# A change to a kernel

A Trainium2 kernel in raw Bass. Each change is traced through the code before it is run; then its result is given, and at the end why.

## The inputs

From the reference program:

~~~python
kernel_name = 'mk_sandwich_d2_jaxref_r8_7ec8b8'
~~~

The reference program's inputs, by name, type and shape:

~~~text
L0_attn_x: float32 [16, 256, 128]
L0_attn_in_proj_w: float32 [128, 512]
L0_attn_conv_w: float32 [256, 4]
L0_attn_conv_b: float32 [256]
L0_attn_x_proj_w: float32 [256, 40]
L0_attn_dt_proj_w: float32 [8, 256]
L0_attn_dt_proj_b: float32 [256]
L0_attn_A_log: float32 [256, 16]
L0_attn_D_param: float32 [256]
L0_attn_out_proj_w: float32 [256, 128]
L0_ffn_wq: float32 [128, 128]
L0_ffn_bq: float32 [128]
L0_ffn_wk: float32 [128, 128]
L0_ffn_bk: float32 [128]
L0_ffn_wv: float32 [128, 128]
L0_ffn_bv: float32 [128]
L0_ffn_wo: float32 [128, 128]
L0_ffn_bo: float32 [128]
L0_ffn_ln1_g: float32 [128]
L0_ffn_ln1_b: float32 [128]
L0_ffn_ln2_g: float32 [128]
L0_ffn_ln2_b: float32 [128]
L0_ffn_wr: float32 [128, 8]
L0_ffn_w1: float32 [8, 128, 512]
L0_ffn_b1: float32 [8, 512]
L0_ffn_w2: float32 [8, 512, 128]
L0_ffn_b2: float32 [8, 128]
L1_attn_W_qkv: float32 [128, 384]
L1_attn_b_qkv: float32 [384]
L1_attn_W_out: float32 [128, 128]
L1_attn_b_out: float32 [128]
L1_ffn_wqkv: float32 [2, 128, 1536]
L1_ffn_q_scale: float32 [2, 64]
L1_ffn_k_scale: float32 [2, 64]
L1_ffn_wo: float32 [2, 512, 128]
L1_ffn_ln_g: float32 [2, 128]
L1_ffn_ln_b: float32 [2, 128]
L1_ffn_w1: float32 [2, 128, 682]
L1_ffn_b1: float32 [2, 682]
L1_ffn_w2: float32 [2, 341, 128]
L1_ffn_b2: float32 [2, 128]
~~~

## The kernel

This version passes the check below. Parts that the changes do not touch are left out, as marked.

~~~python
from contextlib import ExitStack
import numpy as np
import concourse.bass as bass
from concourse import mybir
F32 = mybir.dt.float32
BF16 = mybir.dt.bfloat16
I32, U32 = mybir.dt.int32, mybir.dt.uint32
ALU = mybir.AluOpType
ACT = mybir.ActivationFunctionType
AX = mybir.AxisListType
P = 128
NB, T, C = 16, 256, 128
NTOK = NB * T
EPS = 1e-5
ROW, NOWHERE = C + 1, 1.0e6
NE, CAP, PIVOT = 8, NTOK // 4, NTOK
LIST, NPAIR, FILL = 2 * NTOK, 2 * NTOK, 8
NFILL = 2 * CAP // (P * FILL)
def at_least(eng, sem, value):
    if not isinstance(value, int) or value > 0:
        eng.wait_ge(sem, value)
class Steps:
    def __init__(self, eng, sem, per=0):
        self.eng, self.sem, self.per, self.n, self.base = eng, sem, per, 0, 0
# ... lines 25 to 39 left out
    def ps(self, name, shape=(P, 512), dt=F32):
        return self.ctx.enter_context(self.nc.psum_tensor(f"{self.tag}_ps_{name}", list(shape), dt))
    def sem(self, name):
        self.sems.append(self.ctx.enter_context(self.nc.semaphore(f"{self.tag}_{name}")))
        return self.sems[-1]
# ... lines 45 to 56 left out
    bc = xp[:, :, 8:40]
    sel = np.zeros((96, 32, P), np.float32)
# ... lines 59 to 168 left out
def phase_mamba(nc, w, x_dram, x1_dram, slot_dram, y_dram):
    NG, GT, NCH, SQ = 8, 512, 4, 2
    NS, H, KC = 16, 2, 4
    AHEAD, B_AHEAD = 2, 2
    xv = x_dram.rearrange("(g c p) n -> g p c n", c=NCH, p=P)
    ov = x1_dram.rearrange("(g c p) n -> g p c n", c=NCH, p=P)
    with ExitStack() as ctx:
        m = Arena(nc, ctx, "m")
        ident = m.sb("ident", [P, P])
        in_w = m.sb("in_w", [P, 512])
        convb = m.sb("convb", [P, 256, KC])
        conv_w = m.sb("conv_w", [P, KC, 256])
        conv_b = m.sb("conv_b", [P, H])
        xp_w = m.sb("xp_w", [P, H, 104])
        dt_w = m.sb("dt_w", [P, 256])
        dt_b = m.sb("dt_b", [P, H])
        a_neg = m.sb("a_neg", [P, H, NS])
        d_col = m.sb("d_col", [P, H])
        d_diag = m.sb("d_diag", [P, H, P])
        out_w = m.sb("out_w", [P, H, C])
        sel = m.sb("sel", [96, 32, P], BF16)
        mhalf = m.sb("mhalf", [P, NCH])
        xt = m.sb("xt", [P, NG, NCH, C])
        void = m.sb("void", [P, FILL, ROW])
# ... lines 193 to 203 left out
        bc = [m.sb(f"bc{i}", [96, GT], BF16) for i in range(2)]
# ... lines 205 to 209 left out
        above = m.sb("above", [P, H, GT])
# ... lines 211 to 214 left out
        hs = [m.sb(f"hs{i}", [P, H, GT]) for i in range(2)]
        prod = [m.sb(f"prod{i}", [P, H, GT]) for i in range(2)]
        yg = m.sb("yg", [P, H, GT])
# ... lines 218 to 221 left out
        onmean, shift_out = m.sb("onmean", [P, NCH]), m.sb("shift_out", [P, NCH])
# ... lines 223 to 233 stand in the diff
        w_ready, a_exp = m.sem("w_ready"), m.sem("a_exp")
        var_ready, rstd_ready, xn_ready = m.sem("var_ready"), m.sem("rstd_ready"), m.sem("xn_ready")
        xT_ps, xT_sb, u_mm, u_sb = m.sem("xT_ps"), m.sem("xT_sb"), m.sem("u_mm"), m.sem("u_sb")
        bc_mm, bc_hi, rest_rd, bc_rd = m.sem("bc_mm"), m.sem("bc_hi"), m.sem("rest_rd"), m.sem("bc_rd")
        dt_mm, ln_sb, dt_rd, dtu_rd = m.sem("dt_mm"), m.sem("ln_sb"), m.sem("dt_rd"), m.sem("dtu_rd")
        be_mm, bo_mm, cc_mm, b_sb, da_rd = m.sem("be_mm"), m.sem("bo_mm"), m.sem("cc_mm"), m.sem("b_sb"), m.sem("da_rd")
        bue_rd = m.sem("bue_rd")
        bu_rd, scanned, prod_rd, y_acc = m.sem("bu_rd"), m.sem("scanned"), m.sem("prod_rd"), m.sem("y_acc")
        y_mm, yg_rd, out_mm = m.sem("y_mm"), m.sem("yg_rd"), m.sem("out_mm")
        ovar_ready, orstd_ready, on_rd = m.sem("ovar_ready"), m.sem("orstd_ready"), m.sem("on_rd")
# ... lines 244 to 256 stand in the diff
                                 (sel[:, :, :], w["sel"])):
                    sp.dma_start(dst, src).then_inc(w_in, 16)
# ... lines 259 to 267 stand in the diff
                yv = y_dram.rearrange("(i p r) n -> i p r n", p=P, r=FILL)
                sp.wait_ge(void_rd, 1)
                for e in range(NE):
                    sv = lists[e][PIVOT - CAP:PIVOT + CAP].rearrange("(i p r) n -> i p r n", p=P, r=FILL)
                    for i in range(NFILL):
# ... lines 273 to 279 stand in the diff
                for p in range(2):
                    sp.wait_ge(x1_out[p], 16 * NG // 2)
# ... lines 282 to 288 stand in the diff
                    nc.gpsimd.tensor_tensor(rstd[:, :], ve[:, :], mhalf[:, :], ALU.pow).then_inc(in_rstd, 1)
                    pool.wait_ge(in_rstd, g + 1)
                    nc.gpsimd.tensor_tensor(shift_in[:, :], nmean[:, :], rstd[:, :], ALU.mult).then_inc(rstd_ready, 1)
                def post_rstd(g):
                    pool.wait_ge(ovar_ready, g + 1)
                    at_least(pool, on_act, g)
                    nc.gpsimd.tensor_tensor(orstd[:, :], ove[:, :], mhalf[:, :], ALU.pow).then_inc(out_rstd, 1)
                    pool.wait_ge(out_rstd, g + 1)
                    nc.gpsimd.tensor_tensor(shift_out[:, :], onmean[:, :], orstd[:, :], ALU.mult).then_inc(orstd_ready, 1)
                def step(g, p, s):
                    n = g * NS + s
                    if s == 1:
                        pool.wait_ge(dtu_rd, g + 1)
                    pool.wait_ge(b_sb, (NS // 2) * g + s // 2 + 1)
                    at_least(pool, scanned, n - 1)
                    b2 = bsb[s // 2 % 4][:, :].unsqueeze(1).to_broadcast([P, H, GT])
                    nc.gpsimd.tensor_tensor(bu[s % 4][:, :, :], dtu[p][:, :, :], b2, ALU.mult).then_inc(bu_rd, 1)
# ... lines 306 to 334 stand in the diff
                def inner(g, p, j, taps=range(KC)):
                    bank = pr[(j + 1) % 2]
# ... lines 337 to 343 stand in the diff
                                  start=True, stop=True).then_inc(u_mm, 1)
                        return
                    for k in taps:
                        last = pe.matmul(bank2, conv_w[:, k, j * P:(j + 1) * P], xnT[:, :, k:k + T],
                                         start=(k == 0), stop=(k == KC - 1))
                    if KC - 1 in taps:
                        last.then_inc(u_mm, 1)
                def project(g, p):
                    pe.wait_ge(u_sb, 4 * g + 3)
                    for h in range(H):
                        last = pe.matmul(pr[1][0:104, :], xp_w[:, h, :], u[p][:, h, :], start=(h == 0), stop=(h == 1))
                    last.then_inc(bc_mm, 1)
                def step_size(g, p, h):
                    if h == 0:
                        pe.wait_ge(u_sb, 4 * g + 4)
                        pe.wait_ge(bc_hi, 2 * g + 2)
                    else:
                        pe.wait_ge(rest_rd, g + 1)
                    pe.matmul(pr[h][:, :], dt_w[96:104, h * P:(h + 1) * P], dtr[96:104, :],
                              start=True, stop=True).then_inc(dt_mm, 1)
                def b_row(g, p, s):
                    i = (NS // 2) * g + s // 2
                    if s == 0:
                        pe.wait_ge(bc_rd, g + 1)
                    if s % 2 == 0:
                        at_least(pe, bue_rd, i)
                        pe.matmul(b_ps[0][:, :], sel[:, s, :], bc[p][:, :], start=True, stop=True).then_inc(be_mm, 1)
                    else:
                        at_least(pe, b_sb, i)
# ... lines 373 to 380 stand in the diff
                    if s == 0:
                        at_least(pe, yg_rd, g)
                    for h in range(H):
                        last = pe.matmul(y_ps[h][:, :], ident[:, :], prod[s % 2][:, h, :], start=(s == 0), stop=False)
                    last.then_inc(y_acc, 1)
                def add_skip(g, p):
                    for h in range(H):
                        last = pe.matmul(y_ps[h][:, :], d_diag[:, h, :], u[p][:, h, :], start=False, stop=True)
# ... lines 389 to 449 stand in the diff
                    at_least(act, xT_ps, g)
                    for c in range(NCH):
                        last = nc.scalar.activation(xn[:, c, :], xt[:, g, c, :], ACT.Identity,
                                                    bias=shift_in[:, c:c + 1], scale=rstd[:, c:c + 1])
                    last.then_inc(xn_ready, 1)
                def post_norm(g):
                    act.wait_ge(orstd_ready, g + 1)
                    at_least(act, on_rd, g)
                    for c in range(NCH):
                        last = nc.scalar.activation(on[:, c, :], po[:, c * P:(c + 1) * P], ACT.Identity,
                                                    bias=shift_out[:, c:c + 1], scale=orstd[:, c:c + 1])
                    last.then_inc(on_act, 1)
                def bc_mid(g, p):
                    act.wait_ge(rest_rd, g + 1)
# ... lines 464 to 468 left out
                def copy_xT(g):
                    pool_view = pr[0][:, :].rearrange("p (q t) -> p q t", q=SQ)
                    act.wait_ge(xT_ps, g + 1)
                    at_least(act, u_mm, 4 * g)
                    nc.scalar.copy(xnT[:, :, KC - 1:], pool_view).then_inc(xT_sb, 1)
                def silu(g, p, j):
# ... lines 475 to 478 left out
                    if j < 2:
                        nc.scalar.activation(u[p][:, j, :], bank, ACT.Silu, bias=conv_b[:, j:j + 1]).then_inc(u_sb, 1)
# ... lines 481 to 484 left out
                def bc_high(g, p):
                    act.wait_ge(bc_mm, g + 1)
                    at_least(act, cc_mm, NS * (g - 1))
                    nc.scalar.copy(bc[p][:, :], pr[1][0:96, :]).then_inc(bc_hi, 1)
                    at_least(act, dt_mm, 2 * g)
                    nc.scalar.copy(dtr[96:104, :], pr[1][96:104, :]).then_inc(bc_hi, 1)
                def softplus(g, p):
                    own.turn(g)
                    for h in range(H):
                        act.wait_ge(dt_mm, 2 * g + h + 1)
# ... lines 495 to 501 stand in the diff
                    nc.scalar.activation(lnp[:, :, :], e_abs[:, :, :], ACT.Ln, bias=1.0).then_inc(ln_sb, 1)
                def b_copy(g, p, s):
                    if s % 2 == 1:
                        i = (NS // 2) * g + s // 2
# ... lines 506 to 508 left out
                def decay(g, p, s, h):
                    n = g * NS + s
                    if s == 0:
                        act.wait_ge(dt_rd, 2 * g + h + 1)
# ... lines 513 to 585 stand in the diff
                    for c in range(NCH):
                        pre_own.mark(dve.bn_stats(stat[:, c, :], xt[:, g, c, :]))
# ... lines 588 to 594 left out
                def split(g, p):
                    dve.wait_ge(bc_hi, 2 * g + 2)
                    dve.tensor_tensor(rest[:, :], pr[1][0:96, :], bc[p][:, :], ALU.subtract).then_inc(rest_rd, 1)
# ... lines 598 to 601 left out
                def step_size(g, p):
                    dve.wait_ge(ln_sb, g + 1)
                    at_least(dve, da_rd, 2 * NS * (g - 1))
                    dve.tensor_tensor(dt[p][:, :, :, :].rearrange("p h q t -> p h (q t)"), above[:, :, :], lnp[:, :, :],
                                      ALU.add).then_inc(dt_rd, 2)
                    dve.wait_ge(dt_rd, 2 * g + 2)
                    at_least(dve, bu_rd, NS // 2 * (g - 1))
                    dve.tensor_tensor(dtu[p][:, :, :], dt[p][:, :, :, :].rearrange("p h q t -> p h (q t)"),
                                      u[p][:, :, :], ALU.mult).then_inc(dtu_rd, 1)
# ... lines 611 to 619 left out
                def scan(g, p, s):
# ... lines 621 to 624 left out
                    at_least(dve, prod_rd, n - 1)
# ... lines 626 to 628 left out
                def times_c(g, p, s):
                    n = g * NS + s
# ... lines 631 to 637 stand in the diff
                    at_least(dve, out_mm, g)
                    dve.tensor_tensor(yg[:, 0, :], y_ps[0][:, :], gz[p][:, 0, :], ALU.mult)
                    dve.tensor_tensor(yg[:, 1, :], y_ps[1][:, :], gz[p][:, 1, :], ALU.mult).then_inc(yg_rd, 1)
                def post_stats(g):
                    post_own.turn(g)
                    dve.wait_ge(out_mm, g + 1)
                    for c in range(NCH):
                        post_own.mark(dve.bn_stats(ostat[:, c, :], po[:, c * P:(c + 1) * P]))
# ... lines 646 to 652 left out
                def post_add(g, p, n):
                    dve.wait_ge(on_act, g + 1)
                    at_least(dve, x1_out[p], n)
                    dve.tensor_tensor(xo[p][:, :, :], on[:, :, :], xt[:, g, :, :], ALU.add).then_inc(on_rd, 1)
                def body(g, p, first=False, last=0):
                    for k in range(NS // 2):
                        if last < 2:
                            if k == 5:
# ... lines 661 to 678 stand in the diff
                        elif last < 2:
# ... lines 680 to 697 stand in the diff
        m.clear_semaphores()
def phase_attention(nc, w, x1_dram, xa_dram, slot_dram, routes, placed):
    NH, HD, G, J, HP = 16, 8, 4, 4, 32
    NCH = T // P
    PIECES, LEAD = 4, 6
    MBANK = (1, 1, 1, 0)
    with ExitStack() as ctx:
        m = Arena(nc, ctx, "a")
        ident = m.sb("ident", [P, P])
# ... lines 707 to 712 left out
        mhalf = m.sb("mhalf", [P, NCH])
# ... lines 714 to 740 left out
        mask, before, place = (m.sb(n, [P, NCH, 2, NE]) for n in ("mask", "before", "place"))
# ... lines 742 to 751 left out
        w_in, scaled, w_ready = m.sem("w_in"), m.sem("scaled"), m.sem("w_ready")
        x_in = [m.sem(f"x_in{i}") for i in range(PIECES)]
# ... lines 754 to 769 left out
        with nc.Block() as block:
            @block.sync
            def _(sp):
                n = NB * NCH // PIECES
                xv = x1_dram.rearrange("(i c p) n -> i p c n", c=n, p=P)
                sp.dma_start(xn[:, 0:n, :], xv[0]).then_inc(x_in[0], 16)
# ... lines 776 to 779 left out
                for dst, name in loads:
                    sp.dma_start(dst[:], w[name]).then_inc(w_in, 16)
                for i in range(1, PIECES):
                    sp.dma_start(xn[:, i * n:(i + 1) * n, :], xv[i]).then_inc(x_in[i], 16)
# ... lines 784 to 790 stand in the diff
                for dst, src in zip(routes, (best, which, row, begin, begin_i)):
                    sp.dma_start(dst, src[:]).then_inc(route_out, 16)
# ... lines 793 to 797 left out
            def _(pool):
                pool.wait_ge(w_ready, 1)
                def power(src, dst, ready, done, b):
                    pool.wait_ge(ready, b + 1)
                    nc.gpsimd.tensor_tensor(dst[:, :], src[:, :], mhalf[:, :], ALU.pow).then_inc(done, 1)
# ... lines 803 to 829 left out
            def _(pe):
# ... lines 831 to 923 left out
                def project(b):
                    pe.wait_ge(o2_sb, b + 1)
                    for c in range(NCH):
                        last = pe.matmul(flat[1][:, c * P:(c + 1) * P], oT2[:, c * P:(c + 1) * P], wo[:, :],
                                         start=True, stop=True)
                    last.then_inc(wo_mm, 1)
# ... lines 930 to 1022 left out
# ... lines 1023 to 1029 stand in the diff
                body(NB - 1, 1, last=2)
# ... lines 1031 to 1034 left out
                project(NB - 1)
# ... lines 1036 to 1043 left out
            def _(act):
# ... lines 1045 to 1094 left out
                def turns(k):
                    body(2 * k, 0)
# ... lines 1097 to 1103 stand in the diff
                heads_out(NB - 1)
# ... lines 1105 to 1107 left out
            def _(dve):
# ... lines 1109 to 1115 left out
                dve.wait_ge(w_in, 16 * 19)
# ... lines 1117 to 1309 left out
                def turns(k):
                    body(2 * k, 0)
                    body(2 * k + 1, 1)
# ... lines 1313 to 1335 left out
def phase_experts(nc, w, x1_dram, xa_dram, routes, slot_dram, y_dram, x2_dram, ys_out):
    FD, NF = 512, 4
    NG, GT, NCH = 8, 512, 4
    NC = NTOK // P
    NT, NBUF = NE * CAP // GT, len(ys_out)
    KEPT = 0.8
    xv, xav = (d.rearrange("(c p) n -> p c n", p=P) for d in (x1_dram, xa_dram))
# ... lines 1343 to 1347 left out
        ident = m.sb("ident", [P, P])
# ... lines 1349 to 1355 left out
        mhalf = m.sb("mhalf", [P, NCH])
# ... lines 1357 to 1362 left out
        valid, gate = m.sb("valid", [P, NC, 2]), m.sb("gate", [P, NC, 2])
# ... lines 1364 to 1378 left out
        b_in, l_in, c_in, x_in = m.sem("b_in"), m.sem("l_in"), m.sem("c_in"), m.sem("x_in")
        w_in = [m.sem(f"w_in{e}") for e in range(NE)]
# ... lines 1381 to 1398 left out
                def weights(e):
                    sp.dma_start(w1[:, e, :], w["w1"][:, e, :]).then_inc(w_in[e], 16)
                    sp.dma_start(w2[:, e, :, :], w["w2"][:, e, :, :]).then_inc(w_in[e], 16)
# ... lines 1402 to 1638 left out
WTOK = HOP * (NWIN - 1) + WIN
def phase_windows(nc, w, x2_dram, x3_dram, r_dram):
    NT, TAIL, HD = 18, WTOK - P, 8
    NG, SQ, NCH = NB // 2, 2, 4
    SETS = ((0, 6), (6, 12), (12, 18))
    x_seq = x2_dram.rearrange("(b t) n -> b t n", t=T)
    xv, ov, rv = (d.rearrange("(g p c) n -> g p c n", c=NCH, p=P) for d in (x2_dram, x3_dram, r_dram))
    with ExitStack() as ctx:
        m = Arena(nc, ctx, "w")
        ident, off = m.sb("ident", [P, P]), m.sb("off", [P, P])
        wqkv, bqk, bv = m.sb("wqkv", [P, 3 * C]), m.sb("bqk", [P, 2 * C]), m.sb("bv", [P, 1])
        wx, bo = m.sb("wx", [P, NCH, 512]), m.sb("bo", [P, C])
        mhalf = m.sb("mhalf", [P, 6])
        xt = m.sb("xt", [P, NT, C])
# ... lines 1653 to 1673 left out
        w_in, x_in, w_rd, own_s, ln_s = m.sem("w_in"), [m.sem(f"x_in{i}") for i in range(3)], m.sem("w_rd"), m.sem("own_s"), m.sem("ln_s")
# ... lines 1675 to 1680 left out
        ri_rd, on_rd, oT_rd, y_mm, y_rd = (m.sem(n) for n in ("ri_rd", "on_rd", "oT_rd", "y_mm", "y_rd"))
        var1_rd, rstd1_rd, yn_rd, x3_rd, var2_rd, rstd2_rd, ro_rd = (
            m.sem(n) for n in ("var1_rd", "rstd1_rd", "yn_rd", "x3_rd", "var2_rd", "rstd2_rd", "ro_rd"))
        NW = 7
# ... lines 1685 to 1783 left out
                def project(g):
                    pe.wait_ge(oT_rd, g + 1)
                    at_least(pe, y_rd, g)
                    for h in range(4):
                        last = pe.matmul(y_ps[:, :], oT[:, h, :, :].rearrange("p k d -> p (k d)"), wx[:, h, :], start=(h == 0), stop=(h == 3))
                    last.then_inc(y_mm, 1)
# ... lines 1790 to 1953 left out
def phase_local_attention(nc, w, layer, r_dram, out_dram):
    NH, HD, NP, NCH = 8, 64, 4, 2
# ... lines 1956 to 1960 left out
    with ExitStack() as ctx:
        m = Arena(nc, ctx, tag)
        ident, identb = m.sb("ident", [P, P]), m.sb("identb", [P, P], BF16)
# ... lines 1964 to 1968 left out
        mhalf = m.sb("mhalf", [P, 2 * NH])
# ... lines 1970 to 1976 left out
        c1, c2 = ([m.sb(f"{n}{i}", [P, NH, HD]) for i in range(2)] for n in ("c1", "c2"))
# ... lines 1978 to 1992 left out
        w_in, w_rd, top_s = m.sem("w_in"), m.sem("w_rd"), m.sem("top_s")
# ... lines 1994 to 2001 left out
        NW, U, Q, K = 7, NCH * NP, 0, 1
        with nc.Block() as block:
            @block.sync
            def _(sp):
                for b in range(4):
                    sp.dma_start(rt[b][:, :, :], rv[b]).then_inc(r_in[b], 16)
                    if b == 0:
                        for dst, src in ((ident, w["ident"]), (identb, w["identb"]), (mask, w["band"]),
                                         (wqkv, wv_("wqkv")), (wo, wv_("wo")), (tab, w["rotary"]),
                                         (scale_row, wv_("qk_scale"))):
                            sp.dma_start(dst[:], src).then_inc(w_in, 16)
                def turn(b, i, p, more=True):
                    sp.wait_ge(ro_rd, NCH * (b + 1))
# ... lines 2015 to 2021 stand in the diff
# ... lines 2022 to 2025 left out
            def _(pool):
                pool.wait_ge(w_rd, 2)
                def inverse_norms(b, c):
# ... lines 2029 to 2035 left out
                    nc.gpsimd.tensor_tensor(qs[b % 2][:, c, :], sc[Q][:, :], mhalf[:, 0:NH], ALU.pow).then_inc(qs_rd, 1)
# ... lines 2037 to 2046 left out
            def _(pe):
# ... lines 2048 to 2053 left out
                def project(b, c, x):
                    n = NCH * b + c
                    if c == 0 and x == Q:
                        pe.wait_ge(hT_sb, 2 * (b + 1))
                    at_least(pe, xT_sb[x], (x + 1) * n)
                    pe.matmul(qk_ps[:, x, :], hT[:, c * P:(c + 1) * P], wqkv[:, x * INNER:(x + 1) * INNER],
                              start=True, stop=True).then_inc(x_mm[x], 1)
# ... lines 2061 to 2180 left out
                project(0, 1, Q)
                project(0, 1, K)
                pe.wait_ge(v_sb, 2)
                transpose_r(1, 1)
# ... lines 2185 to 2191 stand in the diff
                body(NB - 1, 3, last=2)
# ... lines 2193 to 2200 left out
            def _(act):
# ... lines 2202 to 2299 left out
                def turns(k):
                    for i in range(4):
# ... lines 2302 to 2308 stand in the diff
                p_copy(NB - 1, U - 2)
# ... lines 2310 to 2312 left out
            def _(dve):
                own = Steps(dve, pn_s, per=0)
                dve.memset(mhalf[:, :], -0.5)
# ... lines 2316 to 2319 left out
                dve.wait_ge(w_in, 16 * NW)
                for c in range(NCH):
                    ins = dve.tensor_tensor(tab[:, c, :, :, :], tab[:, c, :, :, :], scale_row[:, :, :, :], ALU.mult)
# ... lines 2323 to 2414 left out
                def turns(k):
                    for i in range(4):
# ... lines 2417 to 2423 stand in the diff
                divide(NB - 1, U - 1)
# ... lines 2425 to 2427 left out
def phase_local_ffn(nc, w, layer, r_dram, out_dram, x_dram=None):
    NG, NCH, GT, NF = 8, 4, 512, 3
# ... lines 2430 to 2432 left out
    xv = x_dram.rearrange("(g c p) n -> g p c n", c=NCH, p=P) if final else None
    wv_ = lambda name: w[f"{name}_{layer}"]
    with ExitStack() as ctx:
        m = Arena(nc, ctx, f"f{layer}")
        ident, down, carry = m.sb("ident", [P, P]), m.sb("down", [P, P]), m.sb("carry", [P, P])
        w1, w2 = m.sb("w1", [P, 2 * NF, P]), m.sb("w2", [P, NF, C])
        b1, b2 = m.sb("b1", [P, 2 * NF]), m.sb("b2", [P, C])
        lg, lb, mhalf = m.sb("lg", [P, 1]), m.sb("lb", [P, 1]), m.sb("mhalf", [P, NCH])
        rt = m.sb("rt", [P, NG, NCH, C])
        xt = m.sb("xt", [P, NG if final else 1, NCH, C])
# ... lines 2443 to 2457 left out
        w_in, w_rd = m.sem("w_in"), m.sem("w_rd")
# ... lines 2459 to 2463 left out
        NW, LOADS = 10, 2 if final else 1
        with nc.Block() as block:
            @block.sync
            def _(sp):
                def load(g, p):
                    at_least(sp, r_in[p], LOADS * 8 * (g - p))
                    sp.dma_start(rt[:, g, :, :], rv[g]).then_inc(r_in[p], 16)
                    if final:
                        sp.dma_start(xt[:, g, :, :], xv[g]).then_inc(r_in[p], 16)
                load(0, 0)
                for dst, src in ((ident, w["ident"]), (down, w["down"]), (carry, w["carry"]), (w1, wv_("w1p")),
                                 (w2, wv_("w2p")), (b1, wv_("b1p")), (b2, wv_("b2_row")), (lg, wv_("ln_g_col")),
# ... lines 2476 to 2485 stand in the diff
                for p in range(2):
                    sp.wait_ge(r_out[p], 16 * NG // 2)
            @block.gpsimd
            def _(pool):
                pool.wait_ge(w_rd, 1)
                def power(src, dst, ready, done, g):
                    pool.wait_ge(ready, g + 1)
# ... lines 2493 to 2499 stand in the diff
                if final:
# ... lines 2501 to 2503 left out
            def _(pe):
                pe.wait_ge(w_in, 16 * (NW - 1))
# ... lines 2506 to 2513 left out
                def transposes(g):
                    pe.wait_ge(hn_rd, g + 1)
                    at_least(pe, hT_sb, g)
                    for c in range(NCH):
                        last = pe.transpose(t_ps[:, c * P:(c + 1) * P], hn[:, c, :], ident[:, :])
                    last.then_inc(t_mm, 1)
# ... lines 2520 to 2535 left out
                def body(g, p, first=False, last=False):
                    for k in range(2 * NF):
                        hidden(g, p, k)
                        if k == 1 and not last:
                            shifted(g + 1, 1 - p)
                        if k == 3 and not first:
                            output(g - 1, 1 - p)
                    if not last:
                        transposes(g + 1)
# ... lines 2545 to 2547 left out
                def turns(k):
                    body(2 * k + 1, 1)
# ... lines 2550 to 2556 stand in the diff
            @block.scalar
            def _(act):
# ... lines 2559 to 2564 left out
                def affine(g, p):
                    act.wait_ge(t_mm, g + 1)
                    at_least(act, h_mm, 2 * NF * (g - 1))
                    nc.scalar.activation(hT[p][:, :], t_ps[:, :], ACT.Identity, bias=lb[:, 0:1], scale=lg[:, 0:1]).then_inc(hT_sb, 1)
                def gelu(g, p, f):
                    act.wait_ge(h_mm, 2 * NF * g + 2 * f + 1)
                    at_least(act, hid_rd, NF * (g - 2) + f + 1)
                    nc.scalar.activation(gl[p][:, f, :], h_ps[(p + f) % 2][:, :], ACT.Gelu, bias=b1[:, NF + f:NF + f + 1]).then_inc(gl_rd, 1)
                def body(g, p, last=False):
                    gelu(g, p, 0)
                    if not last:
                        gather(g + 1, 1 - p)
                    gelu(g, p, 1)
                    gelu(g, p, 2)
                    if not last:
                        affine(g + 1, 1 - p)
                gather(0, 0)
# ... lines 2582 to 2588 stand in the diff
                body(NG - 1, 1, last=True)
            @block.vector
            def _(dve):
                ln = Steps(dve, ln_s, per=2 * NCH)
                end = Steps(dve, end_s, per=(2 * NCH + 2) if final else 1)
                dve.memset(mhalf[:, :], -0.5)
                dve.wait_ge(w_in, 16 * (NW - 1))
# ... lines 2596 to 2617 left out
                def finish(g, p):
# ... lines 2619 to 2638 left out
                    for c in range(NCH):
                        ins = dve.tensor_scalar(on[:, c, :], rn[:, c, :], mv2[:, c, 0:1], rstd2[:, c:c + 1], ALU.subtract, ALU.mult)
                    end.mark(ins)
                    end.settle()
                    dve.tensor_tensor(ro[p][:, :, :], on[:, :, :], xt[:, g, :, :], ALU.add).then_inc(ro_rd, 1)
                def body(g, p, first=False, last=False):
                    gated(g, p, 0)
                    if not last:
                        norm(g + 1, 1 - p)
                    gated(g, p, 1)
                    if not first:
                        finish(g - 1, 1 - p)
                    gated(g, p, 2)
                norm(0, 0)
                body(0, 0, first=True)
                def turns(k):
                    body(2 * k + 1, 1)
# ... lines 2656 to 2662 stand in the diff
        m.clear_semaphores()
def build_program(nc, w, out):
# ... lines 2665 to 2668 left out
    slots, ys = scratch("slots", (NE * LIST, ROW)), scratch("ys", (NPAIR, C))
# ... lines 2670 to 2698 left out
~~~

## The check

Each version is built for the chip and then run in the instruction-level simulator with its race detector on. The run must end, and the outputs must be finite and agree with the reference within bounds. A version can fail by a data race, a semaphore race, a deadlock, NaN or inf, wrong values, a read of memory that it has not written, or a refusal by the build. The simulator fills memory that was never written with NaN and refuses most reads of bytes that still belong to an earlier tile.

## Change 1, to the kernel above

~~~diff
--- before.py
+++ after.py
@@ -223,11 +223,12 @@
         on = m.sb("on", [P, NCH, C])
         xo = [m.sb(f"xo{i}", [P, NCH, C]) for i in range(2)]
         b_ps = [m.ps(f"b_ps{i}") for i in range(2)]
-        c_ps = m.ps("c_ps")
+        c_ps = [m.ps(f"c_ps{i}") for i in range(2)]
         y_ps = [m.ps(f"y_ps{h}") for h in range(H)]
         pr = [m.ps(f"pr{i}") for i in range(2)]
-        po = m.ps("po")
-        w_in = m.sem("w_in")
+        po = pr[1]
+        w_in, id_in, conv_in = m.sem("w_in"), m.sem("id_in"), m.sem("conv_in")
+        conv_rd, pos_rd, mhalf_rd = m.sem("conv_rd"), m.sem("pos_rd"), m.sem("mhalf_rd")
         x_in = [m.sem(f"x_in{i}") for i in range(2)]
         x1_out = [m.sem(f"x1_out{i}") for i in range(2)]
         pre_step, post_step, act_step = m.sem("pre_step"), m.sem("post_step"), m.sem("act_step")
@@ -244,13 +245,15 @@
         void_rd, filled = m.sem("void_rd"), m.sem("filled")
         in_rstd, out_rstd = m.sem("in_rstd"), m.sem("out_rstd")
         on_act, mid_rd, rest2_rd = m.sem("on_act"), m.sem("mid_rd"), m.sem("rest2_rd")
-        NW = 11
+        NW = 8
         with nc.Block() as block:
             @block.sync
             def _(sp):
-                for dst, src in ((ident[:, :], w["ident"]), (in_w[:, :], w["L0_attn_in_proj_w"]),
-                                 (convb[:, :, :].rearrange("p d k -> p (d k)"), w["conv_rep"]),
-                                 (conv_b[:, :], w["conv_b_col"]),
+                sp.dma_start(xt[:, 0, :, :], xv[0]).then_inc(x_in[0], 16)
+                sp.dma_start(ident[:, :], w["ident"]).then_inc(id_in, 16)
+                sp.dma_start(in_w[:, :], w["L0_attn_in_proj_w"]).then_inc(conv_in, 16)
+                sp.dma_start(convb[:, :, :].rearrange("p d k -> p (d k)"), w["conv_rep"]).then_inc(conv_in, 16)
+                for dst, src in ((conv_b[:, :], w["conv_b_col"]),
                                  (xp_w[:, :, :], w["xp_w"]), (dt_w[96:104, :], w["L0_attn_dt_proj_w"]),
                                  (dt_b[:, :], w["dt_b_col"]), (a_neg[:, :, :], w["A_col"]),
                                  (d_col[:, :], w["D_col"]), (out_w[:, :, :], w["out_w"]),
@@ -259,9 +262,8 @@
                 def load(g, p):
                     at_least(sp, x_in[p], 8 * (g - p))
                     sp.dma_start(xt[:, g, :, :], xv[g]).then_inc(x_in[p], 16)
-                load(0, 0)
                 load(1, 1)
-                with sp.Fori(1, NG // 2) as k:
+                for k in range(1, NG // 2):
                     for p in range(2):
                         load(2 * k + p, p)
                 lists = slot_dram.rearrange("(e q) n -> e q n", e=NE)
@@ -273,7 +275,7 @@
                         sp.dma_start(sv[i], void[:, :, :]).then_inc(filled, 16)
                 for i in range(NPAIR // (P * FILL)):
                     sp.dma_start(yv[i], void[:, :, 0:C]).then_inc(filled, 16)
-                with sp.Fori(0, NG // 2) as k:
+                for k in range(0, NG // 2):
                     for p in range(2):
                         sp.wait_ge(on_rd, 2 * k + p + 1)
                         sp.dma_start(ov[2 * k + p], xo[p][:, :, :]).then_inc(x1_out[p], 16)
@@ -282,7 +284,6 @@
                 sp.wait_ge(filled, 16 * (NE * NFILL + NPAIR // (P * FILL)))
             @block.gpsimd
             def _(pool):
-                pool.wait_ge(w_ready, 1)
                 def pre_rstd(g):
                     pool.wait_ge(var_ready, g + 1)
                     at_least(pool, xn_ready, g)
@@ -306,29 +307,27 @@
                 def body(g, p, first=False, last=0):
                     for s in range(3, NS, 2):
                         step(g, p, s)
-                        if s == 7 and not first:
-                            post_rstd(g - 1)
-                    if last < 1:
-                        pre_rstd(g + 2)
+                        if s == 11 and last < 1:
+                            pre_rstd(g + 2)
+                    if not first:
+                        post_rstd(g - 1)
                     if last < 2:
                         step(g + 1, 1 - p, 1)
+                pool.wait_ge(mhalf_rd, 1)
                 pre_rstd(0)
                 pre_rstd(1)
                 step(0, 0, 1)
                 body(0, 0, first=True)
-                body(1, 1)
-                with pool.Fori(1, NG // 2 - 1) as k:
-                    body(2 * k, 0)
-                    body(2 * k + 1, 1)
+                for g in range(1, NG - 2):
+                    body(g, g % 2)
                 body(NG - 2, 0, last=1)
                 body(NG - 1, 1, last=2)
                 post_rstd(NG - 1)
             @block.tensor
             def _(pe):
-                pe.wait_ge(w_ready, 1)
                 def transposes(g, p):
                     pe.wait_ge(xn_ready, g + 1)
-                    at_least(pe, dt_rd, 2 * g - 1)
+                    at_least(pe, pos_rd, g)
                     for c in range(NCH):
                         last = pe.transpose(pr[0][:, c * P:(c + 1) * P], xn[:, c, :], ident[:, :])
                     last.then_inc(xT_ps, 1)
@@ -337,7 +336,8 @@
                     bank2 = bank[:, :].rearrange("p (q t) -> p q t", q=SQ)
                     if j == 0 and 0 in taps:
                         pe.wait_ge(xT_sb, g + 1)
-                        at_least(pe, dt_rd, 2 * g)
+                        at_least(pe, on_act, g - 2)
+                        at_least(pe, rest_rd, g)
                     if j >= 2:
                         pe.wait_ge(u_sb, 4 * g + j - 1)
                         pe.matmul(bank2, in_w[:, j * P:(j + 1) * P], xnT[:, :, KC - 1:KC - 1 + T],
@@ -373,8 +373,8 @@
                         pe.matmul(b_ps[1][:, :], sel[:, s, :], bc[p][:, :], start=True, stop=True).then_inc(bo_mm, 1)
                 def c_row(g, p, s):
                     n = g * NS + s
-                    at_least(pe, prod_rd, n)
-                    pe.matmul(c_ps[:, :], sel[:, NS + s, :], bc[p][:, :], start=True, stop=True).then_inc(cc_mm, 1)
+                    at_least(pe, prod_rd, n - 1)
+                    pe.matmul(c_ps[s % 2][:, :], sel[:, NS + s, :], bc[p][:, :], start=True, stop=True).then_inc(cc_mm, 1)
                 def add_state(g, p, s):
                     n = g * NS + s
                     pe.wait_ge(prod_rd, n + 1)
@@ -389,61 +389,66 @@
                     last.then_inc(y_mm, 1)
                 def out_proj(g):
                     pe.wait_ge(yg_rd, g + 1)
-                    at_least(pe, on_rd, g)
+                    pe.wait_ge(pos_rd, min(g + 3, NG))
+                    if g == NG - 1:
+                        pe.wait_ge(on_act, g)
                     for c in range(NCH):
                         for h in range(H):
                             last = pe.matmul(po[:, c * P:(c + 1) * P], yg[:, h, c * P:(c + 1) * P], out_w[:, h, :],
                                              start=(h == 0), stop=(h == 1))
                     last.then_inc(out_mm, 1)
                 def body(g, p, first=False, last=False):
+                    q = 1 - p
                     for s in range(NS):
-                        c_row(g, p, s)
+                        if s + 1 < NS:
+                            c_row(g, p, s + 1)
+                        elif not last:
+                            c_row(g + 1, q, 0)
                         if s + B_AHEAD + 1 < NS:
                             b_row(g, p, s + B_AHEAD + 1)
                         elif not last:
-                            b_row(g + 1, 1 - p, s + B_AHEAD + 1 - NS)
+                            b_row(g + 1, q, s + B_AHEAD + 1 - NS)
                         if s > 0:
                             add_state(g, p, s - 1)
-                        if s == 3 and not first:
+                        if s == 12 and not first:
                             out_proj(g - 1)
                         if not last:
+                            if s == 0:
+                                transposes(g + 1, q)
                             if s == 2:
-                                transposes(g + 1, 1 - p)
-                            if 3 <= s < 7:
-                                inner(g + 1, 1 - p, (s - 3) // 2, range(KC // 2) if s % 2 else range(KC // 2, KC))
+                                inner(g + 1, q, 0)
+                            if s == 3:
+                                inner(g + 1, q, 1)
+                            if s == 5:
+                                inner(g + 1, q, 2)
+                                inner(g + 1, q, 3)
                             if s == 7:
-                                inner(g + 1, 1 - p, 2)
-                                inner(g + 1, 1 - p, 3)
-                            if s == 8:
-                                project(g + 1, 1 - p)
+                                project(g + 1, q)
                             if s == 9:
-                                step_size(g + 1, 1 - p, 0)
-                                step_size(g + 1, 1 - p, 1)
+                                step_size(g + 1, q, 0)
+                            if s == 10:
+                                step_size(g + 1, q, 1)
                     add_state(g, p, NS - 1)
                     add_skip(g, p)
+                pe.wait_ge(id_in, 16)
                 transposes(0, 0)
+                pe.wait_ge(conv_rd, 1)
                 for j in range(4):
                     inner(0, 0, j)
+                pe.wait_ge(w_ready, 1)
                 project(0, 0)
                 step_size(0, 0, 0)
                 step_size(0, 0, 1)
-                for s in range(2):
+                for s in range(B_AHEAD + 1):
                     b_row(0, 0, s)
-                b_row(0, 0, 2)
+                c_row(0, 0, 0)
                 body(0, 0, first=True)
-                def turns(k):
-                    body(2 * k + 1, 1)
-                    body(2 * k + 2, 0)
-                for k in range(0, 1):
-                    turns(k)
-                with pe.Fori(1, NG // 2 - 1) as k:
-                    turns(k)
+                for g in range(1, NG - 1):
+                    body(g, g % 2)
                 body(NG - 1, 1, last=True)
                 out_proj(NG - 1)
             @block.scalar
             def _(act):
-                act.wait_ge(w_in, 16 * NW)
-                nc.scalar.activation(a_neg[:, :, :], a_neg[:, :, :], ACT.Exp).then_inc(a_exp, 1)
                 own = Steps(act, act_step, per=3)
                 def pre_norm(g):
                     act.wait_ge(rstd_ready, g + 1)
@@ -495,7 +500,8 @@
                         own.mark(nc.scalar.activation(e_abs[:, h, :], pr[h][:, :], ACT.Abs, bias=dt_b[:, h:h + 1]))
                     at_least(act, dt_rd, 2 * g)
                     for h in range(H):
-                        nc.scalar.activation(above[:, h, :], pr[h][:, :], ACT.Relu, bias=dt_b[:, h:h + 1])
+                        last = nc.scalar.activation(above[:, h, :], pr[h][:, :], ACT.Relu, bias=dt_b[:, h:h + 1])
+                    last.then_inc(pos_rd, 1)
                     own.settle()
                     own.mark(nc.scalar.activation(e_abs[:, :, :], e_abs[:, :, :], ACT.Exp, scale=-1.0))
                     own.settle()
@@ -513,73 +519,84 @@
                     at_least(act, scanned, n - 3)
                     nc.scalar.activation(da[s % 4][:, h, :, 1:], dt[p][:, h, :, 1:], ACT.Exp,
                                          scale=a_neg[:, h, s:s + 1]).then_inc(da_rd, 1)
-                def body(g, p, first=False, last=False):
+                def body(g, p, first=False, last=0):
                     for s in range(NS):
                         if s + B_AHEAD < NS:
                             b_copy(g, p, s + B_AHEAD)
-                        elif not last:
+                        elif last < 2:
                             b_copy(g + 1, 1 - p, s + B_AHEAD - NS)
                         for h in range(H):
                             if s + AHEAD < NS:
                                 decay(g, p, s + AHEAD, h)
-                            elif not last:
+                            elif last < 2:
                                 decay(g + 1, 1 - p, s + AHEAD - NS, h)
-                        if not first and s == 10:
-                            post_norm(g - 1)
-                        if not last:
-                            if s == 0:
-                                pre_norm(g + 1)
+                        if s == 0 and g > 1:
+                            post_norm(g - 2)
+                        if last < 1 and s == 14:
+                            pre_norm(g + 2)
+                        if last < 2:
+                            if s == 2:
+                                copy_xT(g + 1)
                             if s == 4:
-                                copy_xT(g + 1)
+                                silu(g + 1, 1 - p, 0)
+                            if s == 5:
+                                silu(g + 1, 1 - p, 1)
                             if s == 7:
-                                for j in range(4):
-                                    silu(g + 1, 1 - p, j)
-                            if s == 8:
+                                silu(g + 1, 1 - p, 2)
+                                silu(g + 1, 1 - p, 3)
+                            if s == 9:
                                 bc_high(g + 1, 1 - p)
-                            if s == 9:
-                                softplus(g + 1, 1 - p)
                             if s == 11:
                                 bc_mid(g + 1, 1 - p)
+                                softplus(g + 1, 1 - p)
                             if s == 13:
                                 bc_low(g + 1, 1 - p)
-                act.wait_ge(w_ready, 1)
                 pre_norm(0)
                 copy_xT(0)
+                act.wait_ge(w_in, 16 * NW)
+                nc.scalar.activation(a_neg[:, :, :], a_neg[:, :, :], ACT.Exp).then_inc(a_exp, 1)
                 for j in range(4):
                     silu(0, 0, j)
                 bc_high(0, 0)
                 bc_mid(0, 0)
                 bc_low(0, 0)
                 softplus(0, 0)
+                act.wait_ge(w_ready, 1)
                 for s in range(B_AHEAD):
                     b_copy(0, 0, s)
                 for s in range(AHEAD):
                     for h in range(H):
                         decay(0, 0, s, h)
+                pre_norm(1)
                 body(0, 0, first=True)
-                with act.Fori(0, NG // 2 - 1) as k:
-                    body(2 * k + 1, 1)
-                    body(2 * k + 2, 0)
-                body(NG - 1, 1, last=True)
-                post_norm(NG - 1)
+                for g in range(1, NG - 2):
+                    body(g, g % 2)
+                body(NG - 2, 0, last=1)
+                body(NG - 1, 1, last=2)
+                for g in range(NG - 2, NG):
+                    post_norm(g)
             @block.vector
             def _(dve):
                 pre_own = Steps(dve, pre_step, per=2 * NCH)
                 post_own = Steps(dve, post_step, per=2 * NCH)
-                dve.memset(void[:, :, 0:C], 0.0)
-                dve.memset(void[:, :, C:ROW], NOWHERE).then_inc(void_rd, 1)
-                dve.memset(mhalf[:, :], -0.5)
+                dve.memset(mhalf[:, :], -0.5).then_inc(mhalf_rd, 1)
                 dve.memset(xnT[:, :, 0:KC - 1], 0.0)
                 for i in range(4):
                     dve.memset(da[i][:, :, :, 0:1], 0.0)
-                dve.wait_ge(w_in, 16 * NW)
-                dve.wait_ge(a_exp, 1)
-                for k in range(KC):
-                    dve.tensor_tensor(conv_w[:, k, :], in_w[:, 0:256], convb[:, :, k], ALU.mult)
-                for h in range(H):
-                    dve.tensor_scalar(d_diag[:, h, :], ident[:, :], d_col[:, h:h + 1], None, ALU.mult)
-                dve.tensor_scalar(a_neg[:, :, :], a_neg[:, :, :], -1.0, None, ALU.mult).then_inc(w_ready, 1)
-                dve.wait_ge(w_ready, 1)
+                def weights():
+                    dve.wait_ge(conv_in, 32)
+                    for k in range(KC):
+                        ins = dve.tensor_tensor(conv_w[:, k, :], in_w[:, 0:256], convb[:, :, k], ALU.mult)
+                    ins.then_inc(conv_rd, 1)
+                    dve.wait_ge(id_in, 16)
+                    dve.wait_ge(w_in, 16 * NW)
+                    for h in range(H):
+                        dve.tensor_scalar(d_diag[:, h, :], ident[:, :], d_col[:, h:h + 1], None, ALU.mult)
+                    dve.wait_ge(a_exp, 1)
+                    dve.tensor_scalar(a_neg[:, :, :], a_neg[:, :, :], -1.0, None, ALU.mult).then_inc(w_ready, 1)
+                    dve.wait_ge(w_ready, 1)
+                    dve.memset(void[:, :, 0:C], 0.0)
+                    dve.memset(void[:, :, C:ROW], NOWHERE).then_inc(void_rd, 1)
                 def pre_stats(g, p, n):
                     pre_own.turn(g)
                     dve.wait_ge(x_in[p], n)
@@ -631,7 +648,7 @@
                     dve.wait_ge(cc_mm, n + 1)
                     dve.wait_ge(scanned, n + 1)
                     at_least(dve, y_acc, n - 1)
-                    c2 = c_ps[:, :].unsqueeze(1).to_broadcast([P, H, GT])
+                    c2 = c_ps[s % 2][:, :].unsqueeze(1).to_broadcast([P, H, GT])
                     dve.tensor_tensor(prod[s % 2][:, :, :], hs[s % 2][:, :, :], c2, ALU.mult).then_inc(prod_rd, 1)
                 def gate(g, p):
                     dve.wait_ge(y_mm, g + 1)
@@ -661,18 +678,18 @@
                                 split(g + 1, 1 - p)
                             if k == 6:
                                 split_low(g + 1)
+                            if k == 7:
                                 step_size(g + 1, 1 - p)
-                        if last < 1 and k == 7:
+                        if last < 1 and k == 4:
                             pre_stats(g + 2, p, 8 * (g + 2 - p) + 16)
-                        if not first:
-                            if k == 1:
-                                gate(g - 1, 1 - p)
-                            if k == 3:
-                                post_stats(g - 1)
-                            if k == 6:
-                                post_add(g - 1, 1 - p, 8 * (g - 1 - (1 - p)))
+                        if k == 7 and not first:
+                            post_stats(g - 1)
+                        if k == 1 and g > 1:
+                            post_add(g - 2, p, 8 * (g - 2 - p))
                         scan(g, p, 2 * k)
                         scan(g, p, 2 * k + 1)
+                        if k == 0 and not first:
+                            gate(g - 1, 1 - p)
                         times_c(g, p, 2 * k)
                         if 2 * k + 2 < NS:
                             drive(g, p, 2 * k + 2)
@@ -680,18 +697,18 @@
                             drive(g + 1, 1 - p, 0)
                         times_c(g, p, 2 * k + 1)
                 pre_stats(0, 0, 16)
+                weights()
                 pre_stats(1, 1, 16)
                 split(0, 0)
                 split_low(0)
                 step_size(0, 0)
                 drive(0, 0, 0)
                 body(0, 0, first=True)
-                body(1, 1)
-                with dve.Fori(1, NG // 2 - 1) as k:
-                    body(2 * k, 0)
-                    body(2 * k + 1, 1)
+                for g in range(1, NG - 2):
+                    body(g, g % 2)
                 body(NG - 2, 0, last=1)
                 body(NG - 1, 1, last=2)
+                post_add(NG - 2, 0, 8 * (NG - 2))
                 gate(NG - 1, 1)
                 post_stats(NG - 1)
                 post_add(NG - 1, 1, 16 * (NG // 2 - 1))
@@ -784,7 +801,7 @@
                 def store(b, p):
                     sp.wait_ge(xa_rd, b + 1)
                     sp.dma_start(xav[b], xa[p][:, :, :]).then_inc(xa_out[p], 16)
-                with sp.Fori(0, NB // 2) as k:
+                for k in range(0, NB // 2):
                     store(2 * k, 0)
                     store(2 * k + 1, 1)
                 sp.wait_ge(begin_rd, 1)
@@ -1023,7 +1040,7 @@
                 queries(1)
                 body(0, 0, first=True)
                 body(1, 1, early=True)
-                with pe.Fori(1, NB // 2 - 1) as k:
+                for k in range(1, NB // 2 - 1):
                     body(2 * k, 0)
                     body(2 * k + 1, 1)
                 body(NB - 2, 0, last=1)
@@ -1097,7 +1114,7 @@
                     body(2 * k + 1, 1)
                 for k in range(1, 2):
                     turns(k)
-                with act.Fori(2, NB // 2 - 1) as k:
+                for k in range(2, NB // 2 - 1):
                     turns(k)
                 body(NB - 2, 0, last=1)
                 body(NB - 1, 1, last=2)
@@ -2015,7 +2032,7 @@
                     sp.dma_start(ov[b], ro[p][:, :, :]).then_inc(r_out[p], 16)
                     if more:
                         sp.dma_start(rt[i][:, :, :], rv[b + 4]).then_inc(r_in[i], 16)
-                with sp.Fori(0, NB // 4 - 1) as k:
+                for k in range(0, NB // 4 - 1):
                     for i in range(4):
                         turn(4 * k + i, i, i % 2)
                 for i in range(4):
@@ -2185,7 +2202,7 @@
                 turn_q(0, 1)
                 body(0, 0, first=True)
                 body(1, 1)
-                with pe.Fori(0, NB // 4 - 1) as k:
+                for k in range(0, NB // 4 - 1):
                     for i in range(4):
                         body(4 * k + 2 + i, (2 + i) % 4)
                 body(NB - 2, 2, last=1)
@@ -2302,7 +2319,7 @@
                         body(4 * k + 2 + i, (2 + i) % 4)
                 for k in range(0, 1):
                     turns(k)
-                with act.Fori(1, NB // 4 - 1) as k:
+                for k in range(1, NB // 4 - 1):
                     turns(k)
                 body(NB - 2, 2, last=1)
                 body(NB - 1, 3, last=2)
@@ -2417,7 +2434,7 @@
                         body(4 * k + 2 + i, (2 + i) % 4)
                 for k in range(0, 1):
                     turns(k)
-                with dve.Fori(1, NB // 4 - 1) as k:
+                for k in range(1, NB // 4 - 1):
                     turns(k)
                 body(NB - 2, 2, last=1)
                 body(NB - 1, 3, last=2)
@@ -2476,10 +2493,10 @@
                                  (lb, wv_("ln_b_col"))):
                     sp.dma_start(dst[:], src).then_inc(w_in, 16)
                 load(1, 1)
-                with sp.Fori(1, NG // 2) as k:
+                for k in range(1, NG // 2):
                     for p in range(2):
                         load(2 * k + p, p)
-                with sp.Fori(0, NG // 2) as k:
+                for k in range(0, NG // 2):
                     for p in range(2):
                         sp.wait_ge(ro_rd, 2 * k + p + 1)
                         sp.dma_start(ov[2 * k + p], ro[p][:, :, :]).then_inc(r_out[p], 16)
@@ -2493,7 +2510,7 @@
                     nc.gpsimd.tensor_tensor(dst[:, :], src[:, :], mhalf[:, :], ALU.pow).then_inc(done, 1)
                 for g in range(2):
                     power(ve, rstd, var_rd, rstd_rd, g)
-                with pool.Fori(0, NG - 2) as g:
+                for g in range(0, NG - 2):
                     power(ve, rstd, var_rd, rstd_rd, g + 2)
                     if final:
                         power(ve2, rstd2, var2_rd, rstd2_rd, g)
@@ -2550,7 +2567,7 @@
                     body(2 * k + 2, 0)
                 for k in range(0, 1):
                     turns(k)
-                with pe.Fori(1, NG // 2 - 1) as k:
+                for k in range(1, NG // 2 - 1):
                     turns(k)
                 body(NG - 1, 1, last=True)
                 output(NG - 1, 1)
@@ -2582,7 +2599,7 @@
                 affine(0, 0)
                 body(0, 0)
                 body(1, 1)
-                with act.Fori(1, NG // 2 - 1) as k:
+                for k in range(1, NG // 2 - 1):
                     body(2 * k, 0)
                     body(2 * k + 1, 1)
                 body(NG - 2, 0)
@@ -2656,7 +2673,7 @@
                     body(2 * k + 2, 0)
                 for k in range(0, 1):
                     turns(k)
-                with dve.Fori(1, NG // 2 - 1) as k:
+                for k in range(1, NG // 2 - 1):
                     turns(k)
                 body(NG - 1, 1, last=True)
                 finish(NG - 1, 1)
~~~

### Trace

1. The hunks in order.
- PSUM: `c_ps` becomes two banks and `po = pr[1]` replaces its own bank. New semaphores are `id_in`, `conv_in`, `conv_rd`, `pos_rd` and `mhalf_rd`.
- Sync queue: x tile 0 loads first, three weights leave `w_in`, and `NW` goes from 11 to 8.
- Pool: the `w_ready` wait becomes `mhalf_rd`, and `pre_rstd`/`post_rstd` move.
- PE: waits in `transposes`, `inner`, `c_row` and `out_proj` change, and the slots of `body` move.
- ACT: `pos_rd` is incremented after Relu, `pre_norm` runs two groups ahead, and `post_norm` lags two.
- DVE: `weights()` is added, and `gate`, `post_stats`, `post_add`, `pre_stats` and `step_size` move.
- Mamba and later phases: `Fori` loops become Python loops (mamba's also re-sliced).

2. PSUM total. Before: b 2, c 1, y 2, pr 2, po 1 = 8 banks. After: b 2, c 2, y 2, pr 2 = 8. This fits. No SBUF tensor grows.

3. Weights. The loop on `w_in` now carries conv_b, xp_w, dt_w, dt_b, a_neg, d_col, out_w and sel, which is 8 = `NW`. `in_w` and `convb` share `conv_in`, waited at 32, the full count of both. The Trainium skill's DMA page says only the full increment means the data has landed, and 32 is that. `ident` is waited at 16 by PE, and again by DVE before `d_diag`. Conv weights reach PE by `conv_rd`. xp_w, dt_w, sel, out_w and d_diag reach it by `w_ready`, waited before `project(0, 0)`. ACT reads conv_b and dt_b after `act.wait_ge(w_in, 16 * NW)`. The `a_neg` chain is Exp, `a_exp`, negate, `w_ready`, then `decay`. Closed.

4. Do the early memsets reach their readers? `mhalf` has `mhalf_rd`. The `xnT` border precedes `conv_rd` on DVE, and PE waits for that before `inner`. The `da` border is read by DVE scans after `dve.wait_ge(w_ready, 1)`, whose increment is on a later DVE instruction. `void` carries `void_rd`. Closed.

5. Start-up cycle? DVE `pre_stats(0)` feeds pool `pre_rstd(0)`, ACT `pre_norm(0)`, PE `transposes(0)` and ACT `copy_xT(0)`, then comes the Exp with `a_exp`. DVE reaches its `a_exp` wait after `conv_rd`, with nothing needed from it in between. `pre_stats(1)` then feeds `pre_rstd(1)`. ACT's `pre_norm(1)` stands after softplus and the first decays, which need DVE `split(0)` and `step_size(0)`, and neither of those needs `pre_norm(1)`. PE `b_row(0,0,2)` needs `bue_rd` 1 from `drive(0,0,0)`, which needs no c row. No cycle.

6. Bank pr[1], the shared one. PE order in body(g): `inner(g+1,0)` at s=2, `inner 2` at s=5, `project` at s=7, `step_size 1` at s=10, `out_proj(g-1)` at s=12. Does `inner(g+1,0)` overwrite po of g-2 too soon? It waits `on_act` ≥ g-1, which means `post_norm(0..g-2)` finished. `post_norm(g-2)` itself waits `orstd_ready`, which follows `post_stats(g-2)`. For g=2 the value is 1, which is `post_norm(0)`. `rest_rd` ≥ g+1 covers `split(g)`, and the earlier `transposes(g+1)` waited `pos_rd` ≥ g+1, covering softplus(g). Closed.

7. `inner 2` waits `u_sb` 4g'+1 (silu 0 has read pr[1]). `project` waits 4g'+3. `step_size 1` waits `rest_rd` g'+1, and `split` itself waits for both `bc_hi` copies. `out_proj(g-1)` waits `pos_rd` ≥ g+2, the count after softplus(g+1). The increment sits on the second Relu; the skill's PSUM page calls ScalarE's queue strict FIFO, and the same queue held both Abs reads before it. Closed.

8. The last group has no `inner`, so what keeps `out_proj(6)` off po of group 5? Its own waits are `yg_rd` 7 and `pos_rd` min(9, 8) = 8, with no `on_act`. PE at s=12 first runs `add_state(7,1,11)`, which waits `prod_rd` = 124. That is `times_c(7,11)` on DVE, after `post_add(5)` at k=1, which waited `on_act` 6. So `post_norm(5)` is ordered before it by that chain. `out_proj(7)` waits `on_act` 7 explicitly. Closed.

9. Bank pr[0]: transposes(g+1) after `pos_rd` g+1; inner 1 after `xT_sb`; inner 3 after `u_sb` 4g'+2; step_size 0 after `u_sb` 4g'+4. Closed.

10. `c_ps`: `c_row` n waits `prod_rd` ≥ n-1, so times_c(n-2), the last reader of that bank, is done. At s=15 `c_row(g+1,q,0)` reads `bc[q]`, and it has no wait on `bc_rd`. `b_row(g+1,q,0)` was issued at s=13 and waits `bc_rd` g+2. In the prologue `b_row(0,0,0)` precedes it likewise. `bc_high(g')` waits `cc_mm` ≥ 16(g'-1), through the c rows of g'-2, which used the same `bc`. Closed.

11. Deadlock walk, middle body g=3.
- ACT s=2 `copy_xT(4)` needs PE s=0.
- PE s=2 needs that, `times_c(1)` and ACT's s=0 `post_norm(1)`. Pool finished `post_rstd(1)` at the end of body 2.
- PE s=5 needs silu 0 and 1 at ACT s=4 and 5, whose decay(7) needs scan 3 on DVE k=1. There `post_add(1)` needs only `post_norm(1)`.
- PE s=7 needs silu 2 at ACT s=7. ACT s=9 needs project. PE s=10 needs split at DVE k=5, which needs `bc_hi` and c rows to 9.
- ACT s=11 softplus needs `dt_mm` from s=10. PE s=12 `out_proj(2)` needs that and `gate(2)` at k=0.
- DVE k=6 `split_low` needs ACT s=11 `bc_mid`. ACT s=13 `bc_low` needs `split_low`, and PE s=13 needs `bc_low`.
- DVE k=7 `step_size` needs `ln_sb` from s=11, and `post_stats(2)` needs PE s=12. ACT s=14 decay needs `dt_rd` from k=7. `pre_norm(5)` needs pool s=11, fed by DVE k=4.
- PE s=15 needs times_c(14) at k=7, whose c row came at s=13.
- Pool's tail `post_rstd(2)` needs DVE k=7 and `post_norm(1)`.
Every arrow points backward.

12. Gate. `gate(g-1)` at k=0 waits `y_mm` g, set at the end of PE body(g-1), and `out_mm` ≥ g-1 from body(g-1) s=12. `add_state(g,0)` waits `yg_rd` g, and DVE issues the gate before times_c(0). Closed.

13. Counts. `pre_norm` runs for 0, 1, then 2..7. `post_norm` runs for 0..5 in bodies 2..7, then 6 and 7. `post_rstd` runs for 0..6, then 7. `post_add` runs for 0..5, then 6 with n=48, then 7 with n=48. `xo[p]` with three earlier stores gives 48. `pre_stats(2)` waits `x_in[0]` 32, its second load. At the tail `post_norm(6)` follows `post_rstd(6)` and `out_proj(6)`, and releases `out_proj(7)`. Closed.

14. Reuse: `xn` is rewritten by `pre_norm(g+2)` after `xT_ps` g+2. `xnT` waits `u_mm` 4(g+1). `rstd`/`shift_in` wait `xn_ready`. `on` waits `on_rd`. `yg` waits `out_mm`. `above` waits `dt_rd` 2g'. Hidden guards on `gz`, `u` and `ve` are in lines left out, and the diff does not change them.

15. Other phases: the loop bounds are unchanged, bodies take plain integers, and `at_least` skips values ≤ 0. Waits and increments keep the same values.

16. No fault was found. The riskiest access is `out_proj(6)` writing pr[1] while `post_norm(5)` might still read it, and `dve.wait_ge(on_act, g + 1)` in `post_add(5)`, carried on by `prod_rd`, closes it. What remains is risk in the unprinted guards. The forecast is a pass.

Verdict before the run: it passes the check (chance of passing: 88 in 100).

### Result

The version passed the check. It also gave the right result on a Trainium2 chip.

## Why change 1 passed

A near version failed with a data race:

~~~text
PsumBankConflict: PSUM bank conflict (core 0): PE WRITE(m_ps_pr1) and the earlier Activation READ(m_ps_pr1) both use PSUM bank 7, partitions 0-31, and nothing orders them: the earlier instruction is Activation instruction #133 and engine PE is only synchronized with Activation instructions through #125.
Prior Instruction I-1901 : ACT Activation out=[dt.float32@m_above_set+512:[[1024, 128], [1, 512]]] in=[dt.float32@m_ps_pr1_set:[[512, 128], [1, 512]], dt.float32@m_dt_b_set+1:[[2, 128], [1, 1]], 1, 0] func=ActivationFunctionType.Relu  update:S[m_pos_rd]++1
[cut]
~~~

From that version to this one:

~~~diff
--- before.py
+++ after.py
@@ -390,7 +390,6 @@
                 def out_proj(g):
                     pe.wait_ge(yg_rd, g + 1)
-                    if g + 1 < NG:
-                        pe.wait_ge(pos_rd, g + 2)
-                    else:
+                    pe.wait_ge(pos_rd, min(g + 3, NG))
+                    if g == NG - 1:
                         pe.wait_ge(on_act, g)
                     for c in range(NCH):
~~~

The easiest place to break is the shared bank made by `po = pr[1]`. In body(g), PE writes the `step_size(g + 1, q, 1)` result to `pr[1]` at s=10 and `out_proj(g - 1)` overwrites it at s=12. Between them ACT's `softplus(g + 1)` must read it with Abs and Relu. The last Relu carries `last.then_inc(pos_rd, 1)`, so softplus(g+1) brings `pos_rd` to g+2. With the argument g-1, `pe.wait_ge(pos_rd, min(g + 3, NG))` waits for exactly g+2 in every body up to body(NG - 2); in body(NG - 1), which has no softplus(g+1), the `min` caps the wait at NG.

The near version waited `pos_rd` g+2 on its own argument, so out_proj(g-1) waited only for g+1, the count already reached by softplus(g) in the body before. The message names that pair of kinds: PE WRITE to `m_ps_pr1` against the Relu of instruction #133, which reads `m_ps_pr1`, writes `above` at +512 (h=1) and updates `m_pos_rd`, with PE ordered only through #125. The PE instruction is not named; it is likely out_proj(0) in body(1), against softplus(2).

The rule comes from the message and from the Trainium skill's PSUM page: two engines on one bank and quadrant must be ordered. For g = NG - 1 no later softplus exists, and `pe.wait_ge(on_act, g)` protects the previous group's output instead.

The trace in hindsight. The forecast was right. Step 7 decided it: its `pos_rd` ≥ g+2 for out_proj(g-1), "the count after softplus(g+1)", is the count the near version missed by one. Step 16 names another access, out_proj(6) over post_norm(5), as riskiest; that one is closed as step 8 says (`prod_rd` = 124, `on_act` 6), but no run shows it broken. Step 14 leaves the guards on `gz`, `u` and `ve` to lines left out. The pass settles those, and step 11's deadlock walk, for this simulator run, and the chip run gave the right result.

To carry over. When a PSUM bank takes over a second role, work out for each new writer which call index last filled the bank, and check that the wait counts that call's last reader. A wait written in the writer's own index is easily one too low when the writer runs a group or two behind.
